# Three-layer edge-conditioned graph convolution with layer norms and a final residual

A Trainium2 kernel in raw Bass, and a series of changes to it. Each change is traced through the code, then its result is given.

The kernel runs 3 layers over 13 bodies of 32 edge tiles. In each body Pool gathers source-node rows by indirect DMA through `src_t`, the tensor engine forms edge terms from `attr_t` in PSUM, and the vector and scalar engines add the two and apply ReLU. One-hot matmuls then sum the messages per destination node, and a two-matrix network with layer norm yields the next layer's features. A flag computed from the destinations selects either the `general == 0` path or the `Else` path on every engine. All engines are ordered by hand-written semaphores, several of which are given an opening value so that waits for the preceding body pass at the start.

## The inputs

The reference program's inputs, by name, type and shape:

~~~text
x: float32 [3125, 128]
src: int32 [53125]
dst: int32 [53125]
edge_attr_64: float32 [53125, 64]
L0_gnn_eps: float32 [3]
L0_gnn_edge_W: float32 [3, 64, 128]
L0_gnn_edge_b: float32 [3, 128]
L0_gnn_W1: float32 [3, 128, 128]
L0_gnn_b1: float32 [3, 128]
L0_gnn_bn_g: float32 [3, 128]
L0_gnn_bn_b: float32 [3, 128]
L0_gnn_bn_mean: float32 [3, 128]
L0_gnn_bn_var: float32 [3, 128]
L0_gnn_W2: float32 [3, 128, 128]
L0_gnn_b2: float32 [3, 128]
L0_gnn_ln_g: float32 [128]
L0_gnn_ln_b: float32 [128]
~~~

## The kernel

This version passes the check below. Parts that the changes do not touch are left out, as marked.

~~~python
import concourse.bass as bass
from concourse import mybir
from contextlib import ExitStack
NODES, FEAT, EDGE_FEAT, LAYERS, EDGES = 3125, 128, 64, 3, 53125
EPS = 1e-5
P = 128
BANK_COLS = 512
QUAD = 4
SLOTS = 8
MIXED = SLOTS - 1
BLOCK_QUADS = 4
BLOCK_TILES = QUAD * BLOCK_QUADS
BLOCKS_IN_BODY = SLOTS // BLOCK_QUADS
BODY_TILES = QUAD * SLOTS
BODIES = -(-EDGES // (P * BODY_TILES))
EDGE_TILES = BODIES * BODY_TILES
EDGES_PAD = EDGE_TILES * P
QUADS = EDGE_TILES // QUAD
BLOCKS = EDGE_TILES // BLOCK_TILES
NODE_TILE = -(-NODES // BLOCKS)
NODE_TILES = BLOCKS
NODES_PAD = NODE_TILES * NODE_TILE
WINDOW = 64
OVERLAP = BANK_COLS - NODE_TILE
GROUP = BANK_COLS // FEAT
GROUPS = -(-NODE_TILES // GROUP)
GROUP_COLS = GROUP * NODE_TILE
X_PARTS = 3
B2_PARTS = 3
TENSOR_TILES = 2
MIXED_POOL = QUAD - TENSOR_TILES
HOTS = 3 if TENSOR_TILES == 3 else 2
PLACES = {3: [("tile", 0), ("tile", 1), ("tile", 2), ("quad", MIXED)],
          2: [("tile", 0), None, ("tile", 1), ("quad", MIXED)]}[TENSOR_TILES]
USES = [u for u in (("quad", 0), ("quad", 1), ("quad", 2), PLACES[0], ("quad", 3), PLACES[1],
                    ("quad", 4), PLACES[2], ("quad", 5), PLACES[3], ("quad", 6)) if u]
NUSES = len(USES)
E_BANKS = 4
ORDER = [0, 1, 2, 3, 4, 5, 7, 6]
FIRST_ROWS = 2 * TENSOR_TILES * P
VECS = 6
def use(l, i, kind, n):
    return (l * BODIES + i) * NUSES + (USES.index((kind, n)) + 1)
def turn(l, i, k):
    return (l * BODIES + i) * SLOTS + (ORDER.index(k) + 1)
def node(l, t):
    return l * NODE_TILES + t + 1
def build(nc, x, attr, src, src_rows_in, dst, dst_first, edge_w, vecs, w1, w2, b2, ln_g, ln_b, tables, out):
    f32, i32, bf16 = mybir.dt.float32, mybir.dt.int32, mybir.dt.bfloat16
    ALU, ACT, AX = mybir.AluOpType, mybir.ActivationFunctionType, mybir.AxisListType
    NT = NODE_TILE
    with ExitStack() as ctx:
        def sb(name, shape, dt=f32):
            return ctx.enter_context(nc.sbuf_tensor(name, shape, dt))
        def sem(name):
            return ctx.enter_context(nc.semaphore(name))
# ... lines 57 to 71 left out
        hT_all = x_rest[:, :, :].rearrange("p t d -> p (t d)")[:, 0:NODES_PAD]
        we = sb("we", [EDGE_FEAT + 1, LAYERS, FEAT])
        w1_all = sb("w1_all", [P, LAYERS, FEAT])
        w1_cur = sb("w1_cur", [P, FEAT])
        w2_all = sb("w2_all", [P, LAYERS, FEAT])
        b2_rows = sb("b2_rows", [B2_PARTS, LAYERS, FEAT])
        b2_rest = sb("b2_rest", [B2_PARTS, LAYERS, FEAT])
        b2_part = sb("b2_part", [B2_PARTS, LAYERS, FEAT], bf16)
        b2_split = sb("b2_split", [B2_PARTS, LAYERS, FEAT], bf16)
        ones_b = sb("ones_b", [B2_PARTS, P], bf16)
        zeros_b = sb("zeros_b", [1, BANK_COLS], bf16)
        vec = sb("vec", [P, LAYERS, VECS])
        bn_std = sb("bn_std", [P, LAYERS])
        bn_scale = sb("bn_scale", [P, LAYERS])
        bn_bias = sb("bn_bias", [P, LAYERS])
        bn_tmp = sb("bn_tmp", [P, LAYERS])
        eps1 = sb("eps1", [P, LAYERS])
        eps_col = sb("eps_col", [P, 1])
        g_rows = sb("g_rows", [P, FEAT])
        b_rows = sb("b_rows", [P, FEAT])
        ident = sb("ident", [P, P])
        attr_t = sb("attr_t", [EDGE_FEAT + 1, BLOCKS_IN_BODY, BLOCK_TILES * P])
        src_t = sb("src_t", [P, BLOCKS_IN_BODY, BLOCK_TILES], i32)
        rows = sb("rows", [P, SLOTS, QUAD, FEAT])
        pre = sb("pre", [P, 4, QUAD * FEAT])
        msg = sb("msg", [P, 4, QUAD * FEAT])
        onehot = sb("onehot", [P, 4, QUAD, WINDOW])
        src_rows = sb("src_rows", [P, (BODIES + 1) * TENSOR_TILES * P], i32)
        src_hot = sb("src_hot", [NT, HOTS, NODE_TILES, P], bf16)
        node_i = sb("node_i", [P, NODE_TILES], i32)
# ... lines 102 to 109 left out
        dst_rel = sb("dst_rel", [P, EDGE_TILES])
        base_i = sb("base_i", [P, QUADS], i32)
        col_f = sb("col_f", [P, QUADS])
        col_i = sb("col_i", [P, QUADS], i32)
        ends = sb("ends", [P, 4])
        misfits = sb("misfits", [P, 4])
# ... lines 116 to 118 left out
        ps = ctx.enter_context(nc.psum_tensor("ps", [P, 8 * BANK_COLS], f32))
        def bank(b, n=BANK_COLS):
            return ps[:, b * BANK_COLS:b * BANK_COLS + n]
        def e_bank(kind, n):
            return bank(USES.index((kind, n)) % E_BANKS)
        def z_bank(h):
            return bank(E_BANKS + h)
        def zh_cols(h, second):
            return bank(6)[:, second * 256 + h * P:second * 256 + h * P + NT]
        def y_cols(h):
            return ps[0:NT, 7 * BANK_COLS + h * FEAT:7 * BANK_COLS + (h + 1) * FEAT]
        def buffer(k):
            return 3 if k == MIXED else k % 3
        x_loaded = sem("x_loaded")
        edges_loaded = sem("edges_loaded")
        rows_loaded = sem("rows_loaded")
        more_rows_loaded = sem("more_rows_loaded")
        weights_loaded = sem("weights_loaded")
        attr_loaded = [sem(f"attr_loaded{n}") for n in range(BLOCKS_IN_BODY)]
        src_loaded = [sem(f"src_loaded{n}") for n in range(BLOCKS_IN_BODY)]
        ident_zero = sem("ident_zero")
        iota_made = sem("iota_made")
        misfit_ready = sem("misfit_ready")
        misfit_sum = sem("misfit_sum")
        flag_ready = sem("flag_ready")
        eps_ready = sem("eps_ready")
        bn_std_ready = sem("bn_std_ready")
        tables_ready = sem("tables_ready")
        gathered = [sem(f"gathered{n}") for n in range(SLOTS)]
        bank_filled = sem("bank_filled")
        bank_taken = sem("bank_taken")
        hot_ready = sem("hot_ready")
        part_ready = [sem(f"part_ready{n}") for n in range(X_PARTS)]
        rest_ready = sem("rest_ready")
        msg_ready = sem("msg_ready")
        onehot_ready = sem("onehot_ready")
        segment_done = sem("segment_done")
        flushed = sem("flushed")
        w1_ready = sem("w1_ready")
        x_eps_ready = sem("x_eps_ready")
        xT_ready = sem("xT_ready")
        z_ready = sem("z_ready")
        h_ready = sem("h_ready")
        hT_ready = sem("hT_ready")
        y_ready = sem("y_ready")
        stats_ready = sem("stats_ready")
        var_ready = sem("var_ready")
        std_ready = sem("std_ready")
        rstd_ready = sem("rstd_ready")
        norm_ready = sem("norm_ready")
        x_ready = sem("x_ready")
        table_ready = sem("table_ready")
        dve_step = sem("dve_step")
        last_var = sem("last_var")
        last_std = sem("last_std")
        out_ready = sem("out_ready")
        out_stored = sem("out_stored")
        g_filled = sem("g_filled")
        g_taken = sem("g_taken")
        g_msg = sem("g_msg")
        g_hot = sem("g_hot")
        g_used = sem("g_used")
        g_layer = sem("g_layer")
        g_step = sem("g_step")
        waits_passed = {name: sem(f"waits_passed_{name}") for name in ("pool", "act", "dve", "pe")}
        block = ctx.enter_context(nc.Block())
        def wait_alone(eng, name, semaphore, value):
            eng.wait_ge(semaphore, value)
            eng.sem_inc(waits_passed[name], 1)
        def one(array, l):
            return array[:, bass.ds(l, 1), :].rearrange("p a d -> p (a d)")
        def groups():
            return [slice(g * GROUP, min((g + 1) * GROUP, NODE_TILES)) for g in range(GROUPS)]
        @block.sync
        def _(sp):
            sp.dma_start(dst_i[:, :], dst).then_inc(edges_loaded, 16)
            sp.dma_start(first_i[:, :], dst_first).then_inc(edges_loaded, 16)
            sp.dma_start(src_rows[:, 0:FIRST_ROWS], src_rows_in[:, 0:FIRST_ROWS]).then_inc(rows_loaded, 16)
            def load_src(i, n):
                sp.dma_start(src_t[:, n, :], src[bass.ds((i * BLOCKS_IN_BODY + n) * P, P), :]).then_inc(src_loaded[n], 16)
            def load_attr(i, n):
                sp.dma_start(attr_t[0:EDGE_FEAT, n, :],
                             attr[bass.ds((i * BLOCKS_IN_BODY + n) * EDGE_FEAT, EDGE_FEAT), :]).then_inc(attr_loaded[n], 16)
            sp.wait_ge(flag_ready, 1)
            general = sp.value_load(flag[0:1, 0:1])
            with sp.If(general == 0):
                with sp.Fori(0, LAYERS) as l:
                    with sp.Fori(0, BODIES) as i:
                        for n in range(BLOCKS_IN_BODY):
                            sp.wait_ge(bank_taken, use(l, i, "quad", min((n + 1) * BLOCK_QUADS, MIXED) - 1))
                            load_src(i, n)
                            sp.wait_ge(bank_filled, use(l, i, "quad", min((n + 1) * BLOCK_QUADS, MIXED) - 1))
                            load_attr(i, n)
            with sp.Else():
                with sp.Fori(0, LAYERS) as l:
                    with sp.Fori(0, BODIES) as i:
                        for n in range(BLOCKS_IN_BODY):
                            q = l * QUADS + i * SLOTS + (n + 1) * BLOCK_QUADS
                            sp.wait_ge(g_taken, q)
                            load_src(i, n)
                            load_attr(i, n)
            for g, ts in enumerate(groups()):
                sp.wait_ge(out_ready, g + 1)
                sp.dma_start(out[ts.start * NT:ts.stop * NT, :].rearrange("(t p) d -> p t d", p=NT),
                             result[:, ts, :]).then_inc(out_stored, 16)
            sp.wait_ge(out_stored, 16 * GROUPS)
        @block.gpsimd
        def _(pool):
            def gather(source, k, tiles=QUAD):
                for j in range(tiles):
                    c = (k % BLOCK_QUADS) * QUAD + j
                    pool.indirect_dma_start(
                        rows[:, k, j, :], None, source,
                        bass.IndirectOffsetOnAxis(ap=src_t[:, k // BLOCK_QUADS, c:c + 1], axis=0),
                    ).then_inc(gathered[k], 16)
            nc.gpsimd.iota(base_i[:, :], pattern=[[-NT, BLOCKS], [0, BLOCK_QUADS]], base=NT,
                           channel_multiplier=0).then_inc(iota_made, 1)
            nc.gpsimd.iota(iota_i[:, :], pattern=[[1, BANK_COLS]], base=0, channel_multiplier=0).then_inc(iota_made, 1)
            nc.gpsimd.iota(node_i[:, :], pattern=[[NT, NODE_TILES]], base=0, channel_multiplier=1).then_inc(iota_made, 1)
            nc.gpsimd.memset(ident[:, :], 0.0).then_inc(ident_zero, 1)
            pool.wait_ge(ident_zero, 1)
            nc.gpsimd.affine_select(out=ident[:, :], in_=ident[:, :], compare_op=ALU.not_equal, fill=1.0,
                                    base=0, pattern=[[-1, P]], channel_multiplier=1).then_inc(iota_made, 1)
            pool.wait_ge(flag_ready, 1)
            general = pool.value_load(flag[0:1, 0:1])
            for l, source in enumerate([x] + tables):
                with pool.If(general == 0):
                    if l >= 1:
                        pool.wait_ge(table_ready, 16 * NODE_TILES * l)
                    with pool.Fori(0, BODIES) as i:
                        for k in ORDER:
                            if k % BLOCK_QUADS == 0:
                                pool.wait_ge(src_loaded[k // BLOCK_QUADS], (i + (1 + l * BODIES)) * 16)
                            wait_alone(pool, "pool", bank_taken, use(l, i, "quad", k))
                            gather(source, k, MIXED_POOL if k == MIXED else QUAD)
                with pool.Else():
                    if l >= 1:
                        pool.wait_ge(table_ready, 16 * l)
                    with pool.Fori(0, BODIES) as i:
                        for k in range(SLOTS):
                            if k % BLOCK_QUADS == 0:
                                pool.wait_ge(src_loaded[k // BLOCK_QUADS], (i + (1 + l * BODIES)) * 16)
                            wait_alone(pool, "pool", g_taken, i * SLOTS + (l * QUADS + k + 1))
                            gather(source, k)
        @block.scalar
        def _(act):
# ... lines 265 to 277 left out
            def scaled(l, t, h, upto=None):
                nc.scalar.activation(x_eps[:, h, :], one(x_cur, t), ACT.Identity,
                                     scale=eps1[0:NT, bass.ds(l, 1)]).then_inc(x_eps_ready, 1)
            def hidden(l, t, h, upto=None):
                wait_alone(act, "act", h_ready, node(l, upto or t))
                nc.scalar.activation(hT[:, h, :], zh_cols(h, 1), ACT.Relu, scale=bn_scale[:, bass.ds(l, 1)],
                                     bias=bn_bias[:, bass.ds(l, 1)]).then_inc(hT_ready, 1)
            def deviation(l, t, h, upto=None):
                act.wait_ge(var_ready, node(l, t))
                nc.scalar.activation(std[:, h:h + 1], mean_var[:, h, 1:2], ACT.Sqrt,
                                     bias=eps_col[0:NT, :]).then_inc(std_ready, 1)
            def features(l, t, h, upto=None):
                wait_alone(act, "act", norm_ready, node(l, t))
                nc.scalar.activation(one(x_cur, t), norm[:, h, :], ACT.Relu).then_inc(x_ready, 1)
                wait_alone(act, "act", x_ready, node(l, t) + NODE_TILES)
                for n, table in enumerate(tables):
                    with act.If(l == n):
                        act.dma_start(table[bass.ds(t * NT, NT), :], one(x_cur, t)).then_inc(table_ready, 16)
            def message(l, i, k):
                act.wait_ge(bank_taken, use(l, i, "quad", k) + NUSES)
                nc.scalar.activation(msg[:, buffer(k), :], pre[:, buffer(k), :], ACT.Relu).then_inc(msg_ready, 1)
            def body(l, i, nodes):
# ... lines 300 to 316 left out
                message(l, i, 5)
                message(l, i, MIXED)
                if nodes:
                    deviation(l, t1, 1)
# ... lines 321 to 323 left out
            with act.If(general == 0):
                with act.Fori(0, LAYERS) as l:
                    wait_alone(act, "act", x_ready, (l + 1) * NODE_TILES)
                    nc.scalar.activation(w1_cur[:, :], one(w1_all, l), ACT.Copy).then_inc(w1_ready, 1)
# ... lines 328 to 330 left out
                    body(l, 0, False)
                    with act.Fori(1, BODIES) as i:
                        body(l, i, True)
                    last = ((NODE_TILES - 2, 0), (NODE_TILES - 1, 1))
# ... lines 335 to 337 left out
            with act.Else():
                with act.Fori(0, LAYERS) as l:
                    wait_alone(act, "act", x_ready, (l + 1) * NODE_TILES)
                    nc.scalar.activation(result, x_cur[:, :, :], ACT.Identity,
                                         scale=eps1[0:NT, bass.ds(l, 1)]).then_inc(x_eps_ready, 1)
                    with act.Fori(0, BODIES) as i:
                        for k in range(SLOTS):
                            act.wait_ge(g_taken, l * QUADS + i * SLOTS + (SLOTS + k + 1))
                            nc.scalar.activation(msg[:, k % 2, :], pre[:, k % 2, :], ACT.Relu).then_inc(g_msg, 1)
                    step = l * 6
# ... lines 348 to 373 left out
        def _(dve):
            done = [0]
            def step(ins):
                done[0] += 1
                ins.then_inc(dve_step, 1)
                dve.wait_ge(dve_step, done[0])
            nc.vector.memset(eps_col[:, :], EPS).then_inc(eps_ready, 1)
            nc.vector.memset(attr_t[EDGE_FEAT:EDGE_FEAT + 1, :, :], 1.0)
            nc.vector.memset(ones[:, :], 1.0)
            nc.vector.memset(zeros_b[:, :], 0.0)
            nc.vector.memset(b2_split[:, :, :], 0.0)
            step(nc.vector.memset(ones_b[:, :], 1.0))
            for semaphore, value in ((bank_filled, NUSES), (bank_taken, NUSES), (flushed, 2),
                                     (g_filled, SLOTS), (g_taken, SLOTS), (g_used, 1)):
                dve.sem_inc(semaphore, value)
            dve.wait_ge(edges_loaded, 32)
            dve.wait_ge(iota_made, 4)
            nc.vector.tensor_copy(dst_f[:, :], dst_i[:, :])
            step(nc.vector.tensor_copy(first_f[:, :], first_i[:, :]))
            nc.vector.tensor_tensor(dst_rel[:, :], dst_f[:, :], first_f[:, :], ALU.subtract)
            step(nc.vector.tensor_tensor(col_f[:, :], first_f[:, 0:EDGE_TILES:QUAD], base_i[:, :], ALU.add))
            nc.vector.tensor_reduce(ends[:, 0:1], dst_rel[:, :], AX.X, ALU.max)
            nc.vector.tensor_reduce(ends[:, 1:2], dst_rel[:, :], AX.X, ALU.min)
            nc.vector.tensor_reduce(ends[:, 2:3], col_f[:, :], AX.X, ALU.max)
            step(nc.vector.tensor_reduce(ends[:, 3:4], col_f[:, :], AX.X, ALU.min))
            nc.vector.tensor_scalar(misfits[:, 0:1], ends[:, 0:1], float(WINDOW), None, ALU.is_ge)
            nc.vector.tensor_scalar(misfits[:, 1:2], ends[:, 1:2], 0.0, None, ALU.is_lt)
# ... lines 401 to 416 left out
            for n in range(B2_PARTS):
                left = b2_rows if n == 0 else b2_rest
                step(nc.vector.tensor_copy(b2_part[:, :, :], left[:, :, :]))
                step(nc.vector.scalar_tensor_tensor(b2_split[:, :, :], b2_part[:, :, :], ident[0:B2_PARTS, n:n + 1],
# ... lines 421 to 424 left out
            def hot(tile, j):
                nc.vector.tensor_tensor(
                    src_hot[:, j % HOTS, :, :],
                    src_rows[0:NT, bass.ds(tile * P, P)].unsqueeze(1).to_broadcast([NT, NODE_TILES, P]),
                    node_f[0:NT, :].unsqueeze(2).to_broadcast([NT, NODE_TILES, P]),
                    ALU.is_equal).then_inc(hot_ready, 1)
            def add_rows(l, i, k):
                dve.wait_ge(bank_filled, use(l, i, "quad", k) + NUSES)
                n = MIXED_POOL if k == MIXED else QUAD
                dve.wait_ge(gathered[k], (i + 1 + l * BODIES) * (16 * n))
                nc.vector.tensor_tensor(pre[:, buffer(k), 0:n * FEAT], e_bank("quad", k)[:, 0:n * FEAT],
                                        rows[:, k, 0:n, :].rearrange("p j d -> p (j d)"),
                                        ALU.add).then_inc(bank_taken, 1)
            def add_parts(l, i, j):
                dve.wait_ge(bank_filled, use(l, i, "tile", j) + NUSES)
                c = (MIXED_POOL + j) * FEAT
                nc.vector.tensor_reduce(pre[:, 3, c:c + FEAT],
                                        e_bank("tile", j)[:, 0:X_PARTS * FEAT].rearrange("p (n d) -> p d n", n=X_PARTS),
                                        AX.X, ALU.add).then_inc(bank_taken, 1)
            def windows(l, i, k):
                nc.vector.tensor_tensor(
                    onehot[:, buffer(k), :, :],
                    iota_f[:, 0:WINDOW].unsqueeze(1).to_broadcast([P, QUAD, WINDOW]),
                    dst_rel[:, bass.ds(i * BODY_TILES + k * QUAD, QUAD)].unsqueeze(2).to_broadcast([P, QUAD, WINDOW]),
                    ALU.is_equal).then_inc(onehot_ready, 1)
            def flush(l, s, h, first=False):
                dve.wait_ge(flushed, l * BLOCKS + (s + 2))
                dve.wait_ge(segment_done, l * BLOCKS + (s + 1))
                if first:
                    nc.vector.tensor_copy(z_sum[:, 0:BANK_COLS], z_bank(h)).then_inc(flushed, 1)
                    return
                nc.vector.tensor_tensor(z_sum[:, bass.ds(s * NT, OVERLAP)], z_sum[:, bass.ds(s * NT, OVERLAP)],
                                        z_bank(h)[:, 0:OVERLAP], ALU.add)
                nc.vector.tensor_copy(z_sum[:, bass.ds(s * NT + OVERLAP, NT)], z_bank(h)[:, OVERLAP:]).then_inc(flushed, 1)
            def node_sum(l, t, h, upto=None):
                dve.wait_ge(flushed, l * BLOCKS + ((BLOCKS if upto else t + 2) + 2))
                dve.wait_ge(xT_ready, node(l, upto or t))
                nc.vector.tensor_tensor(zT[:, h, :], zh_cols(h, 0), z_sum[:, bass.ds((t + 1) * NT, NT)],
                                        ALU.add).then_inc(z_ready, 1)
            def node_stats(l, t, h, upto=None):
                dve.wait_ge(y_ready, node(l, upto or t))
                nc.vector.bn_stats(stats[:, h, :], y_cols(h)).then_inc(stats_ready, 1)
                wait_alone(dve, "dve", stats_ready, node(l, t))
                nc.vector.bn_aggr(mean_var[:, h, :], stats[:, h, :]).then_inc(var_ready, 1)
            def node_norm(l, t, h, upto=None):
                dve.wait_ge(std_ready, node(l, t))
                nc.vector.reciprocal(rstd[:, h:h + 1], std[:, h:h + 1]).then_inc(rstd_ready, 1)
                dve.wait_ge(var_ready, node(l, t))
                nc.vector.scalar_tensor_tensor(norm[:, h, :], y_cols(h), mean_var[:, h, 0:1], g_rows[0:NT, :],
                                               ALU.subtract, ALU.mult).then_inc(rstd_ready, 1)
                dve.wait_ge(rstd_ready, node(l, t) * 2)
                nc.vector.scalar_tensor_tensor(norm[:, h, :], norm[:, h, :], rstd[:, h:h + 1], b_rows[0:NT, :],
                                               ALU.mult, ALU.add).then_inc(norm_ready, 1)
            def body(l, i, nodes):
                t0, t1 = i * 2 - 2, i * 2 - 1
                def quad(k):
                    add_rows(l, i, k)
                    windows(l, i, k)
                def place(n):
                    if PLACES[n] == ("quad", MIXED):
                        quad(MIXED)
                    elif PLACES[n]:
                        j = PLACES[n][1]
                        hot(i * TENSOR_TILES + (j + 1), (j + 1) % TENSOR_TILES)
                        add_parts(l, i, j)
# ... lines 490 to 534 left out
            with dve.Else():
                with dve.Fori(0, LAYERS) as l:
                    with dve.Fori(0, BODIES) as i:
                        for k in range(SLOTS):
                            q = l * QUADS + i * SLOTS + k
                            dve.wait_ge(g_filled, q + (SLOTS + 1))
                            dve.wait_ge(gathered[k], (i + 1 + l * BODIES) * (16 * QUAD))
                            nc.vector.tensor_tensor(pre[:, k % 2, :], bank(7), rows[:, k, :, :].rearrange("p j d -> p (j d)"),
                                                    ALU.add).then_inc(g_taken, 1)
                            for j in range(QUAD):
                                for g in range(GROUPS):
                                    dve.wait_ge(g_used, (q * QUAD + j) * GROUPS + (g + 1))
                                    nc.vector.tensor_scalar(
                                        onehot_all[:, :], iota_f[:, 0:GROUP_COLS], float(g * GROUP_COLS),
                                        dst_f[:, bass.ds(i * BODY_TILES + (k * QUAD + j), 1)],
                                        ALU.add, ALU.is_equal).then_inc(g_hot, 1)
                    at = l * 6
# ... lines 552 to 575 left out
                    ins.then_inc(g_step, 1)
            dve.wait_ge(x_ready, (LAYERS + 1) * NODE_TILES)
            def last_stats(ts):
                step(nc.vector.tensor_tensor(x_in[:, ts, :], x_in[:, ts, :], x_cur[:, ts, :], ALU.add))
                for t in range(ts.start, ts.stop):
                    ins = nc.vector.bn_stats(stats[:, t, :], x_in[:, t, :])
                step(ins)
                for t in range(ts.start, ts.stop):
                    ins = nc.vector.bn_aggr(mean_var[:, t, :], stats[:, t, :])
                ins.then_inc(last_var, 1)
            def last_norm(g, ts):
                dve.wait_ge(last_std, g + 1)
                step(nc.vector.reciprocal(rstd[:, ts], std[:, ts]))
                for t in range(ts.start, ts.stop):
                    ins = nc.vector.tensor_scalar(result[:, t, :], x_in[:, t, :], mean_var[:, t, 0:1], rstd[:, t:t + 1],
                                                  ALU.subtract, ALU.mult)
                ins.then_inc(out_ready, 1)
# ... lines 593 to 598 left out
        def _(pe):
# ... lines 600 to 603 left out
            def edge_term(l, k, j, cols):
                c = ((k % BLOCK_QUADS) * QUAD + j) * P
                return nc.tensor.matmul(cols, attr_t[:, k // BLOCK_QUADS, c:c + P], one(we, l),
                                        start=True, stop=True, skip_group_check=True)
            def wait_bank(l, i, kind, n):
                at = USES.index((kind, n))
                if at >= E_BANKS:
                    pe.wait_ge(bank_taken, use(l, i, *USES[at - E_BANKS]) + NUSES)
                else:
                    last = max(u for u in range(NUSES) if u % E_BANKS == at)
                    pe.wait_ge(bank_taken, use(l, i, *USES[last]))
            def edge_terms(l, i, k):
                if k == 0:
                    pe.wait_ge(attr_loaded[0], (i + 1 + l * BODIES) * 16)
                wait_bank(l, i, "quad", k)
                for j in range(MIXED_POOL if k == MIXED else QUAD):
                    ins = edge_term(l, k, j, e_bank("quad", k)[:, j * FEAT:(j + 1) * FEAT])
                ins.then_inc(bank_filled, 1)
            def gather_tile(l, i, j):
                if j == 0:
                    pe.wait_ge(attr_loaded[1], (i + 1 + l * BODIES) * 16)
                    pe.wait_ge(part_ready[2], l + 1)
                wait_bank(l, i, "tile", j)
                to = e_bank("tile", j)
                edge_term(l, MIXED, MIXED_POOL + j, to[:, 0:FEAT])
                pe.wait_ge(hot_ready, (i + l * BODIES) * TENSOR_TILES + (j + 1))
                for t in range(NODE_TILES):
                    ins = nc.tensor.matmul(to[:, 0:X_PARTS * FEAT], src_hot[:, j % HOTS, t, :],
                                           x_parts[:, t, :, :].rearrange("p n d -> p (n d)"),
                                           start=False, stop=t == NODE_TILES - 1, skip_group_check=True)
                ins.then_inc(bank_filled, 1)
            def clear(l, i, h):
                pe.wait_ge(flushed, (l * BODIES + i) * 2 + (h + 1))
                nc.tensor.matmul(z_bank(h), ones_b[0:1, :], zeros_b[:, :], start=True, stop=False, skip_group_check=True)
            def scatter(l, i, k, cols):
                pe.wait_ge(onehot_ready, turn(l, i, k))
                pe.wait_ge(msg_ready, turn(l, i, k))
                h = k // BLOCK_QUADS
                for j in range(QUAD):
                    ins = nc.tensor.matmul(ps[:, bass.ds(cols[k] + (E_BANKS + h) * BANK_COLS, WINDOW)],
                                           msg[:, buffer(k), j * FEAT:(j + 1) * FEAT], onehot[:, buffer(k), j, :],
                                           start=False, stop=False, skip_group_check=True)
                if k in (BLOCK_QUADS - 1, ORDER[-1]):
                    ins.then_inc(segment_done, 1)
            def transposed(l, t, h, upto=None):
                pe.wait_ge(x_eps_ready, node(l, t))
                nc.tensor.matmul(zh_cols(h, 0), x_eps[:, h, :], ident[0:NT, 0:NT],
                                 start=True, stop=True, skip_group_check=True).then_inc(xT_ready, 1)
            def hidden(l, t, h, upto=None):
                pe.wait_ge(w1_ready, l + 1)
                pe.wait_ge(z_ready, node(l, upto or t))
                nc.tensor.matmul(zh_cols(h, 1), w1_cur[:, :], zT[:, h, :],
                                 start=True, stop=True, skip_group_check=True).then_inc(h_ready, 1)
            def output(l, t, h, upto=None):
                wait_alone(pe, "pe", hT_ready, node(l, upto or t))
                nc.tensor.matmul(y_cols(h), ones_b[:, 0:NT], one(b2_split, l), start=True, stop=False, skip_group_check=True)
                nc.tensor.matmul(y_cols(h), hT[:, h, :], one(w2_all, l),
                                 start=False, stop=True, skip_group_check=True).then_inc(y_ready, 1)
            def body(l, i, nodes):
                t0, t1 = i * 2 - 2, i * 2 - 1
                _, cols = nc.values_load_multi_w_load_instructions(
                    col_i[0:1, bass.ds(i * SLOTS, SLOTS)], engines=[mybir.EngineType.PE],
                    min_val=0, max_val=BANK_COLS - WINDOW)
                def place(n):
                    if PLACES[n] == ("quad", MIXED):
                        edge_terms(l, i, MIXED)
                    elif PLACES[n]:
                        gather_tile(l, i, PLACES[n][1])
# ... lines 672 to 704 left out
            with pe.If(general == 0):
                with pe.Fori(0, LAYERS) as l:
                    body(l, 0, False)
                    with pe.Fori(1, BODIES) as i:
                        body(l, i, True)
                    last = ((NODE_TILES - 2, 0), (NODE_TILES - 1, 1))
# ... lines 711 to 713 left out
            with pe.Else():
                with pe.Fori(0, LAYERS) as l:
                    pe.wait_ge(x_eps_ready, l + 1)
                    for g, ts in enumerate(groups()):
                        for t in range(ts.start, ts.stop):
                            c = g * BANK_COLS + (t - ts.start) * NT
                            nc.tensor.matmul(ps[:, c:c + NT], result[:, t, :], ident[0:NT, 0:NT],
                                             start=t == ts.start, stop=False, skip_group_check=True)
                    with pe.Fori(0, BODIES) as i:
                        for k in range(SLOTS):
                            q = l * QUADS + i * SLOTS + k
                            if k % BLOCK_QUADS == 0:
                                pe.wait_ge(attr_loaded[k // BLOCK_QUADS], (i + 1 + l * BODIES) * 16)
                            pe.wait_ge(g_taken, q + SLOTS)
                            for j in range(QUAD):
                                ins = edge_term(l, k, j, bank(7)[:, j * FEAT:(j + 1) * FEAT])
                            ins.then_inc(g_filled, 1)
                            pe.wait_ge(g_msg, q + 1)
                            for j in range(QUAD):
                                for g in range(GROUPS):
                                    pe.wait_ge(g_hot, (q * QUAD + j) * GROUPS + (g + 1))
                                    nc.tensor.matmul(bank(g, GROUP_COLS), msg[:, k % 2, j * FEAT:(j + 1) * FEAT],
                                                     onehot_all[:, :], start=False, stop=False,
                                                     skip_group_check=True).then_inc(g_used, 1)
                    pe.wait_ge(g_used, (l + 1) * (EDGE_TILES * GROUPS) + 1)
                    pe.sem_inc(g_layer, 1)
                    at = l * 6
                    pe.wait_ge(w1_ready, l + 1)
                    pe.wait_ge(g_step, at + 1)
                    for g, ts in enumerate(groups()):
                        n = (ts.stop - ts.start) * NT
                        ins = nc.tensor.matmul(bank(g, n), w1_cur[:, :], zT_all[:, g * GROUP_COLS:g * GROUP_COLS + n],
                                               start=True, stop=True, skip_group_check=True)
                    ins.then_inc(g_step, 1)
                    wait_alone(pe, "pe", g_step, at + 3)
                    for g, ts in enumerate(groups()):
                        n = ts.stop - ts.start
                        nc.tensor.matmul(ps[0:NT, g * BANK_COLS:g * BANK_COLS + n * FEAT], ones_b[:, 0:NT],
                                         b2_split[:, bass.ds(l, 1), :].to_broadcast([B2_PARTS, n, FEAT]),
                                         start=True, stop=False, skip_group_check=True)
                        for t in range(ts.start, ts.stop):
                            c = g * BANK_COLS + (t - ts.start) * FEAT
                            ins = nc.tensor.matmul(ps[0:NT, c:c + FEAT], hT_all[:, t * NT:(t + 1) * NT], one(w2_all, l),
                                                   start=False, stop=t == ts.stop - 1, skip_group_check=True)
                    ins.then_inc(g_step, 1)
def kernel(**inputs):
    import numpy as np
    import concourse.bacc as bacc
    from concourse.bass_utils import run_bass_kernel_spmd
    def pad(a, n, value=0):
        a = np.asarray(a)
        filled = np.full((n,) + a.shape[1:], value, a.dtype)
        filled[:a.shape[0]] = a
        return filled
    def rows(name, n):
        a = np.asarray(inputs[name])
        return np.ascontiguousarray(np.broadcast_to(a[None], (n,) + a.shape))
    dst = pad(inputs["dst"], EDGES_PAD, NODES).reshape(EDGE_TILES, P)
    src = pad(inputs["src"], EDGES_PAD)
    tensor_src = src.reshape(BODIES, SLOTS, QUAD * P)[:, MIXED, MIXED_POOL * P:]
    attr = pad(inputs["edge_attr_64"], EDGES_PAD)
    eps = np.broadcast_to(np.asarray(inputs["L0_gnn_eps"])[:, None], (LAYERS, FEAT))
    columns = [inputs["L0_gnn_" + k] for k in ("b1", "bn_g", "bn_b", "bn_mean", "bn_var")] + [eps]
    arrays = {
        "x": pad(inputs["x"], NODES_PAD),
        "attr": attr.reshape(BLOCKS, BLOCK_TILES * P, EDGE_FEAT).transpose(0, 2, 1).reshape(BLOCKS * EDGE_FEAT, -1),
        "src": src.reshape(BLOCKS, BLOCK_TILES, P).transpose(0, 2, 1).reshape(BLOCKS * P, BLOCK_TILES),
        "src_rows": np.broadcast_to(np.concatenate([tensor_src, tensor_src[:1]]).reshape(1, -1),
                                    (P, (BODIES + 1) * TENSOR_TILES * P)),
        "dst": dst.T,
        "dst_first": np.broadcast_to(np.repeat(dst[::QUAD, 0], QUAD), (P, EDGE_TILES)),
        "edge_w": np.concatenate([np.asarray(inputs["L0_gnn_edge_W"]),
                                  np.asarray(inputs["L0_gnn_edge_b"])[:, None]], 1).transpose(1, 0, 2),
        "vecs": np.stack([np.asarray(c) for c in columns], -1).transpose(1, 0, 2),
        "w1": np.asarray(inputs["L0_gnn_W1"]).transpose(1, 0, 2),
        "w2": np.asarray(inputs["L0_gnn_W2"]).transpose(1, 0, 2),
        "b2": rows("L0_gnn_b2", B2_PARTS),
        "ln_g": rows("L0_gnn_ln_g", P),
        "ln_b": rows("L0_gnn_ln_b", P),
    }
    arrays = {k + "_dram": np.ascontiguousarray(v) for k, v in arrays.items()}
    nc = bacc.Bacc("TRN2", target_bir_lowering=False, num_devices=1)
    args = [nc.dram_tensor(k, v.shape, mybir.dt.from_np(v.dtype), kind="ExternalInput").ap() for k, v in arrays.items()]
    tables = [nc.dram_tensor(f"table{n}_dram", (NODES_PAD, FEAT), mybir.dt.float32, kind="Internal").ap()
              for n in range(LAYERS - 1)]
    out = nc.dram_tensor("out_dram", (NODES_PAD, FEAT), mybir.dt.float32, kind="ExternalOutput").ap()
    build(nc, *args, tables, out)
    result = run_bass_kernel_spmd(nc, [arrays], core_ids=[0])
    return result.results[0]["out_dram"][:NODES]
~~~

## The check

Each version is built for the chip and then run in the instruction-level simulator with its race detector on. The run must end, and the outputs must be finite and agree with the reference within bounds. A version can fail by a data race (a PSUM bank conflict among them), a semaphore race, a deadlock, NaN or inf, wrong values, a read of memory that it has not written, or a refusal by the build. The simulator fills memory that was never written with NaN and refuses most reads of bytes that still belong to an earlier tile.

## Change 1, to the kernel above

This one passes the check and is taken as given; a later change starts from it.

~~~diff
--- before.py
+++ after.py
@@ -180,7 +180,7 @@
         g_used = sem("g_used")
         g_layer = sem("g_layer")
         g_step = sem("g_step")
-        waits_passed = {name: sem(f"waits_passed_{name}") for name in ("pool", "act", "dve", "pe")}
+        waits_passed = {name: sem(f"waits_passed_{name}") for name in ("sp", "pool", "act", "dve", "pe")}
         block = ctx.enter_context(nc.Block())
         def wait_alone(eng, name, semaphore, value):
             eng.wait_ge(semaphore, value)
@@ -768,6 +768,8 @@
     def rows(name, n):
         a = np.asarray(inputs[name])
         return np.ascontiguousarray(np.broadcast_to(a[None], (n,) + a.shape))
+    def twice(blocks):
+        return np.concatenate([blocks, blocks[:BLOCKS_IN_BODY]])
     dst = pad(inputs["dst"], EDGES_PAD, NODES).reshape(EDGE_TILES, P)
     src = pad(inputs["src"], EDGES_PAD)
     tensor_src = src.reshape(BODIES, SLOTS, QUAD * P)[:, MIXED, MIXED_POOL * P:]
@@ -776,8 +778,8 @@
     columns = [inputs["L0_gnn_" + k] for k in ("b1", "bn_g", "bn_b", "bn_mean", "bn_var")] + [eps]
     arrays = {
         "x": pad(inputs["x"], NODES_PAD),
-        "attr": attr.reshape(BLOCKS, BLOCK_TILES * P, EDGE_FEAT).transpose(0, 2, 1).reshape(BLOCKS * EDGE_FEAT, -1),
-        "src": src.reshape(BLOCKS, BLOCK_TILES, P).transpose(0, 2, 1).reshape(BLOCKS * P, BLOCK_TILES),
+        "attr": twice(attr.reshape(BLOCKS, BLOCK_TILES * P, EDGE_FEAT).transpose(0, 2, 1)).reshape(-1, BLOCK_TILES * P),
+        "src": twice(src.reshape(BLOCKS, BLOCK_TILES, P).transpose(0, 2, 1)).reshape(-1, BLOCK_TILES),
         "src_rows": np.broadcast_to(np.concatenate([tensor_src, tensor_src[:1]]).reshape(1, -1),
                                     (P, (BODIES + 1) * TENSOR_TILES * P)),
         "dst": dst.T,
~~~

## Change 2, on top of change 1

~~~diff
--- before.py
+++ after.py
@@ -199,24 +199,32 @@
             def load_attr(i, n):
                 sp.dma_start(attr_t[0:EDGE_FEAT, n, :],
                              attr[bass.ds((i * BLOCKS_IN_BODY + n) * EDGE_FEAT, EDGE_FEAT), :]).then_inc(attr_loaded[n], 16)
+            for n in range(BLOCKS_IN_BODY):
+                load_src(0, n)
+                load_attr(0, n)
             sp.wait_ge(flag_ready, 1)
             general = sp.value_load(flag[0:1, 0:1])
             with sp.If(general == 0):
                 with sp.Fori(0, LAYERS) as l:
                     with sp.Fori(0, BODIES) as i:
                         for n in range(BLOCKS_IN_BODY):
-                            sp.wait_ge(bank_taken, use(l, i, "quad", min((n + 1) * BLOCK_QUADS, MIXED) - 1))
-                            load_src(i, n)
-                            sp.wait_ge(bank_filled, use(l, i, "quad", min((n + 1) * BLOCK_QUADS, MIXED) - 1))
-                            load_attr(i, n)
+                            for k in range(n * BLOCK_QUADS, (n + 1) * BLOCK_QUADS):
+                                tiles = MIXED_POOL if k == MIXED else QUAD
+                                wait_alone(sp, "sp", gathered[k], (i + 1 + l * BODIES) * (16 * tiles))
+                            load_src(i + 1, n)
+                            sp.wait_ge(bank_filled, use(l, i, "quad", min((n + 1) * BLOCK_QUADS, MIXED) - 1) + NUSES)
+                            load_attr(i + 1, n)
             with sp.Else():
                 with sp.Fori(0, LAYERS) as l:
                     with sp.Fori(0, BODIES) as i:
                         for n in range(BLOCKS_IN_BODY):
-                            q = l * QUADS + i * SLOTS + (n + 1) * BLOCK_QUADS
-                            sp.wait_ge(g_taken, q)
-                            load_src(i, n)
-                            load_attr(i, n)
+                            for k in range(n * BLOCK_QUADS, (n + 1) * BLOCK_QUADS):
+                                wait_alone(sp, "sp", gathered[k], (i + 1 + l * BODIES) * (16 * QUAD))
+                            load_src(i + 1, n)
+                            sp.wait_ge(g_taken, l * QUADS + i * SLOTS + (SLOTS + (n + 1) * BLOCK_QUADS))
+                            load_attr(i + 1, n)
+            for semaphore in src_loaded + attr_loaded:
+                sp.wait_ge(semaphore, (LAYERS * BODIES + 1) * 16)
             for g, ts in enumerate(groups()):
                 sp.wait_ge(out_ready, g + 1)
                 sp.dma_start(out[ts.start * NT:ts.stop * NT, :].rearrange("(t p) d -> p t d", p=NT),
~~~

The change loads body 0's blocks before `flag_ready`, makes both loops load body `i + 1` behind waits on `gathered`, `bank_filled` and `g_taken`, and awaits all loads at the end. Two things are to be checked: whether those waits cover every reader of `src_t` and `attr_t` before each overwrite, and whether each count on `src_loaded` and `attr_loaded` matches the body its reader needs, across layers too.

`src_t[:, n, :]` is read by the gathers of the four `k` in block `n`. Each body adds 64 to `gathered[k]`, or 32 for `k == MIXED` under `general == 0`, and SP awaits exactly those multiples before `load_src(i + 1, n)`. `attr_t` is read by `edge_term`. `bank_filled` opens at `NUSES`, so `+ NUSES` asks for body `i`'s own quad 3, fifth in `USES`, or quad 6, the tenth and last. Both `"tile"` uses read block 1. Matmuls complete in program order (the Trainium skill, "TensorE: Matmul & The Clock Gate"). In `Else`, `g_taken` opens at 8 and its add waits on `g_filled`. Both overwrites follow their readers.

The preload adds 16 and each trip 16, so `(i + 1 + l * BODIES) * 16` covers the preload and every trip before `(l, i)`; the newest carried body `i`. For `i` = 0 in a later layer it was body 13, blocks 26 and 27, the appended copies of blocks 0 and 1. The preload feeds the first gathers, so SP's first wait is met. The last count, 40 × 16, is awaited.

Verdict: it passes the check.

Result: the version passed the check.

## Change 3, on top of change 2

~~~diff
--- before.py
+++ after.py
@@ -223,8 +223,6 @@
                             load_src(i + 1, n)
                             sp.wait_ge(g_taken, l * QUADS + i * SLOTS + (SLOTS + (n + 1) * BLOCK_QUADS))
                             load_attr(i + 1, n)
-            for semaphore in src_loaded + attr_loaded:
-                sp.wait_ge(semaphore, (LAYERS * BODIES + 1) * 16)
             for g, ts in enumerate(groups()):
                 sp.wait_ge(out_ready, g + 1)
                 sp.dma_start(out[ts.start * NT:ts.stop * NT, :].rearrange("(t p) d -> p t d", p=NT),
~~~

The change removes the sync engine's closing waits on every semaphore in `src_loaded` and `attr_loaded`, which stood between the loops and the stores of `result`. Two things are to be checked: whether the last `load_src` and `load_attr` transfers are certain to have completed when the kernel ends, and whether every load whose data is read from `src_t` or `attr_t` is awaited by its reader.

The preload adds 16 to each of the four semaphores, and the 3 × 13 = 39 trips add 16 each, so each receives 40 × 16. The waits on `gathered`, `bank_filled` and `g_taken` order the issue of the last trip's loads, not their completion. The readers' largest wait, at `l` = 2 and `i` = 12, is (12 + 1 + 26) × 16 = 624. After the loops SP waits only on `out_ready` and `out_stored`. The Trainium skill, "DMA: Bandwidth & Descriptors", states that completion is not FIFO per issuing engine, and here a finished store does not prove that an earlier load has completed. The fortieth increment of `src_loaded` and `attr_loaded`, for both `n`, is ordered before nothing when the program ends.

The readers of body `(l, i)` wait for `(i + 1 + l * BODIES) * 16`, which covers the preload and all earlier trips, so 39 loads per semaphore are awaited. The fortieth carries block 26 or 27 again, and nobody reads that copy. No value in `out` depends on it, so a chip's results would stand; the unobserved increments are the semaphore race.

Verdict: it fails with a semaphore race.

Result: the version failed with a semaphore race.

~~~text
SemaphoreRace: The program ends on core 0 but no engine of the core is ordered after these semaphore increments. Wait for each on core 0 before the program ends (a plain Pool drain also waits for Pool's own DMAs):
  semaphore $105 attr_loaded0: SP (I-112) (incremented it to 640)
  semaphore $106 attr_loaded1: SP (I-141) (incremented it to 640)
  semaphore $107 src_loaded0: SP (I-98) (incremented it to 640)
  semaphore $108 src_loaded1: SP (I-131) (incremented it to 640)
~~~

## Change 4, on top of change 2

~~~diff
--- before.py
+++ after.py
@@ -210,7 +210,7 @@
                         for n in range(BLOCKS_IN_BODY):
                             for k in range(n * BLOCK_QUADS, (n + 1) * BLOCK_QUADS):
                                 tiles = MIXED_POOL if k == MIXED else QUAD
-                                wait_alone(sp, "sp", gathered[k], (i + 1 + l * BODIES) * (16 * tiles))
+                                sp.wait_ge(gathered[k], (i + 1 + l * BODIES) * (16 * tiles))
                             load_src(i + 1, n)
                             sp.wait_ge(bank_filled, use(l, i, "quad", min((n + 1) * BLOCK_QUADS, MIXED) - 1) + NUSES)
                             load_attr(i + 1, n)
@@ -219,12 +219,10 @@
                     with sp.Fori(0, BODIES) as i:
                         for n in range(BLOCKS_IN_BODY):
                             for k in range(n * BLOCK_QUADS, (n + 1) * BLOCK_QUADS):
-                                wait_alone(sp, "sp", gathered[k], (i + 1 + l * BODIES) * (16 * QUAD))
+                                sp.wait_ge(gathered[k], (i + 1 + l * BODIES) * (16 * QUAD))
                             load_src(i + 1, n)
                             sp.wait_ge(g_taken, l * QUADS + i * SLOTS + (SLOTS + (n + 1) * BLOCK_QUADS))
                             load_attr(i + 1, n)
-            for semaphore in src_loaded + attr_loaded:
-                sp.wait_ge(semaphore, (LAYERS * BODIES + 1) * 16)
             for g, ts in enumerate(groups()):
                 sp.wait_ge(out_ready, g + 1)
                 sp.dma_start(out[ts.start * NT:ts.stop * NT, :].rearrange("(t p) d -> p t d", p=NT),
~~~

The change replaces the sync engine's `wait_alone` calls on `gathered[k]` with plain `sp.wait_ge` calls, and removes its closing waits on `src_loaded` and `attr_loaded`. Two things are to be checked: whether all the successive waits on `gathered[k]` still hold before `load_src(i + 1, n)` writes `src_t`, and whether the last prefetched loads are certain to have completed when the kernel ends.

`wait_alone` is `eng.wait_ge(semaphore, value)` followed by `eng.sem_inc(waits_passed[name], 1)`, and at these calls the diff drops only the increment. The four waits of a block stand on SP in front of `load_src(i + 1, n)`, so all four must be met before that DMA is issued. Their values are unchanged: 64 per body, or 32 where `tiles` is `MIXED_POOL`. `gathered[k]` grows only by its gathers' 16s, so a wait once met stays met. `src_t` is still written after its readers.

The preload and the 3 × 13 trips issue 40 loads per semaphore, each adding 16. Pool's and the tensor engine's largest waits on them, at `l` = 2 and `i` = 12, are 39 × 16 = 624. SP's waits after the loops are on `out_ready`, raised by the vector engine, and on `out_stored`, raised by the stores. Neither covers the last trip's `load_src(13, n)` and `load_attr(13, n)`.

Those four final increments are ordered before nothing at the program's end, which is a semaphore race. What these last loads write is never read, so values in `out` would not be harmed on a chip.

Verdict: it fails with a semaphore race.

Result: the version failed with a semaphore race.

~~~text
SemaphoreRace: The program ends on core 0 but no engine of the core is ordered after these semaphore increments. Wait for each on core 0 before the program ends (a plain Pool drain also waits for Pool's own DMAs):
  semaphore $105 attr_loaded0: SP (I-108) (incremented it to 640)
  semaphore $106 attr_loaded1: SP (I-133) (incremented it to 640)
  semaphore $107 src_loaded0: SP (I-94) (incremented it to 640)
  semaphore $108 src_loaded1: SP (I-123) (incremented it to 640)
~~~
